# A change to a kernel

A Trainium2 kernel in raw Bass. Each change is traced through the code before it is run; then its result is given, and at the end why.

## The inputs

The reference program's inputs, by name, type and shape:

~~~text
x: float32 [32, 128, 128]
cond_1024: float32 [32, 128]
L0_cond_weight: float32 [128, 128]
L1_cond_conv_b: float32 [128]
L1_cond_Wp: float32 [128, 128]
L1_cond_bp: float32 [128]
L1_cond_Ws: float32 [128, 64]
L1_cond_bs: float32 [64]
L1_cond_A_log: float32 [64]
L1_cond_dt_log: float32 [64]
L1_cond_Wo: float32 [64, 128]
L1_cond_bo: float32 [128]
L2_cond_W: float32 [128, 256]
L2_cond_b: float32 [128]
L2_cond_alpha: float32 [128]
L3_cond_Wxz: float32 [128, 128]
L3_cond_bxz: float32 [128]
L3_cond_Whz: float32 [128, 128]
L3_cond_bhz: float32 [128]
L3_cond_Wxr: float32 [128, 128]
L3_cond_bxr: float32 [128]
L3_cond_Whr: float32 [128, 128]
L3_cond_bhr: float32 [128]
L3_cond_Wxh: float32 [128, 128]
L3_cond_bxh: float32 [128]
L3_cond_Whh: float32 [128, 128]
L3_cond_bhh: float32 [128]
L3_cond_Whq: float32 [128, 128]
L3_cond_bhq: float32 [128]
~~~

## The kernel

This version passes the check below. Parts that the changes do not touch are left out, as marked.

~~~python
import concourse.bass as bass
from concourse import mybir
from contextlib import ExitStack
BATCH = 32
TIME = 128
CH = 128
N_STATE = 64
COLS = TIME * BATCH
STEPS = 4
CHUNK = STEPS * BATCH
CHUNKS = TIME // STEPS
BANK = 512
SLABS = COLS // BANK
BLOCK = 32
WINDOWS = TIME // BLOCK
WCOLS = BLOCK * BATCH
GROUPS = CH // BLOCK
ROWLEN = 2 * BLOCK
HALF_B = BATCH // 2
LEAD = 6
EPS = 1e-8
WEIGHTS = ["l0", "wp_b", "wp_c", "wpp_b", "wpp_c", "ws", "wo", "l2_h", "l2_z",
           "hr", "hz", "hh", "xr", "xz", "xh", "hq"]
VECTORS = ["conv_b", "bp_b", "bp_c", "bs", "bo", "a_log", "dt_log", "l2_b", "alpha",
           "bxr", "bhr", "bxz", "bhz", "bxh", "bhh"]
def build(nc, x, cond, weights, vectors, bhq, out):
    f32 = mybir.dt.float32
    ACT = mybir.ActivationFunctionType
    ALU = mybir.AluOpType
    ctx = ExitStack()
    with ctx:
        def sb(name, shape):
            return ctx.enter_context(nc.sbuf_tensor(name, shape, f32))
        def sem(name):
            return ctx.enter_context(nc.semaphore(name))
# ... lines 36 to 43 left out
        log_in = sb("log_in", [128, TIME * HALF_B + 2])
# ... lines 45 to 50 left out
        x2 = sb("x2", [CH, COLS])
# ... lines 52 to 63 left out
        ident = sb("ident", [128, 128])
        flip = sb("flip", [BATCH, BATCH])
        ones = sb("ones", [128, CHUNK])
        proj_b = sb("proj_b", [128, 2])
        dt_a = sb("dt_a", [128, 2])
        leak = sb("leak", [CH, 1])
        gbias = sb("gbias", [CH, 3])
        dbias = sb("dbias", [CH, 4, CH])
        warm = sb("warm", [128, 1])
        r_sb = sb("r_sb", [CH, BATCH])
        z_sb = sb("z_sb", [CH, BATCH])
        q_sb = sb("q_sb", [CH, BATCH])
        zh_sb = sb("zh_sb", [CH, BATCH])
        omz_sb = sb("omz_sb", [CH, BATCH])
        cand_sb = sb("cand_sb", [CH, BATCH])
        new_sb = sb("new_sb", [CH, BATCH])
        hid = sb("hid", [CH, 2, STEPS, BATCH])
        g_sb = sb("g_sb", [CH, BATCH])
        gx_sb = sb("gx_sb", [CH, BATCH])
        s_sb = sb("s_sb", [CH, BATCH])
        h2 = sb("h2", [CH, 2, STEPS, BATCH])
        x3 = sb("x3", [CH, 2, CHUNK])
        y_sb = sb("y_sb", [128, 2, CH])
        filt_dram = nc.dram_tensor("filt_dram", [(CH + 1) * ROWLEN], f32, kind="Internal")
        ps = ctx.enter_context(nc.psum_tensor("ps", [128, 8, BANK], f32))
        ps_r = [ps[:, 0, 0:CHUNK], ps[:, 1, 0:CHUNK]]
        ps_z = [ps[:, 2, 0:CHUNK], ps[:, 3, 0:CHUNK]]
        ps_c = [ps[:, 4, 0:CHUNK], ps[:, 5, 0:CHUNK]]
        ps_g = ps[:, 6, 0:CHUNK]
        ps_y = ps[:, 7, 0:CHUNK]
        SMALL = 7
        def w(name):
            return w_sb[:, WEIGHTS.index(name), :]
        def vec(name):
            k = VECTORS.index(name)
            return v_sb[:, k:k + 1]
        dt = soft[:, TIME * HALF_B + 1:TIME * HALF_B + 2]
        SOFT_AD = slice(TIME * HALF_B, TIME * HALF_B + 2)
        def soft_cols(j):
            return slice(j * BANK, (j + 1) * BANK)
        def bcast(t, n):
            return t[:, :].rearrange("p (o b) -> p o b", o=1).to_broadcast([CH, n, BATCH])
        def tb(t, lo, n):
            return t[:, lo:lo + n].rearrange("p (t b) -> p t b", b=BATCH)
        ld_cond, ld_w0, ld_w, ld_v, ld_bhq = (
# ... lines 109 to 111 left out
        const_ready = sem("const_ready")
# ... lines 113 to 115 left out
        norm_mm, norm_in, norm_root, norm_step = (
            sem(n) for n in ("norm_mm", "norm_in", "norm_root", "norm_step"))
        x_turned, xT_done, xs_done, l0_mm, l0_scaled, x1_done = (
            sem(n) for n in ("x_turned", "xT_done", "xs_done", "l0_mm", "l0_scaled", "x1_done"))
        win_done, conv_mm, conv_done = sem("win_done"), sem("conv_mm"), sem("conv_done")
        pb_mm, pb_done = sem("pb_mm"), sem("pb_done")
        relu_done, abs_done, exp_done, log_done, soft_done = (
            sem(n) for n in ("relu_done", "abs_done", "exp_done", "log_done", "soft_done"))
        decay_step = sem("decay_step")
        u_mm, b_mm, c_mm, u_done = sem("u_mm"), sem("b_mm"), sem("c_mm"), sem("u_done")
        c_done = sem("c_done")
        drive_done, scan_done, gated_done, y_mm, x2_done = (
            sem(n) for n in ("drive_done", "scan_done", "gated_done", "y_mm", "x2_done"))
        vec_done = sem("vec_done")
        pre_g, pre_sig, pre_gx, pre_s, pre_h = (
            sem(n) for n in ("pre_g", "pre_sig", "pre_gx", "pre_s", "pre_h"))
        r_ready, z_ready, c_ready, g_ready = (
            sem(n) for n in ("r_ready", "z_ready", "c_ready", "g_ready"))
        r_sig, z_sig, c_tanh, g_sig, h2_done = (
            sem(n) for n in ("r_sig", "z_sig", "c_tanh", "g_sig", "h2_done"))
        q_done, zh_done, omz_done, new_done, hid_done, gx_done, s_done = (
            sem(n) for n in ("q_done", "zh_done", "omz_done", "new_done", "hid_done", "gx_done",
                             "s_done"))
        x3_done, y_ready, y_done = sem("x3_done"), sem("y_ready"), sem("y_done")
        out_sent = [sem("out_sent_even"), sem("out_sent_odd")]
# ... lines 141 to 143 left out
        def _(sp_eng):
            sp_eng.dma_start(cond_nat[:, :], cond).then_inc(ld_cond, 16)
            x_v = x.rearrange("b (c s) d -> s b c d", s=STEPS)
            hc = CHUNKS // 2
            for half in range(2):
                for s in range(STEPS):
                    sp_eng.dma_start(x_nat[s * BATCH:(s + 1) * BATCH, half * hc:(half + 1) * hc, :],
                                     x_v[s, :, half * hc:(half + 1) * hc, :]).then_inc(ld_x[half], 16)
            sp_eng.wait_ge(filt_done, 2)
            sp_eng.dma_start(filt_dram[0:CH * ROWLEN].rearrange("(d m) -> d m", m=ROWLEN),
                             filt[:, :]).then_inc(st_filt, 16)
            sp_eng.dma_start(filt_dram[CH * ROWLEN:(CH + 1) * ROWLEN].rearrange("(o m) -> o m", o=1),
                             filt_end[:, :]).then_inc(st_filt, 16)
            sp_eng.wait_ge(st_filt, 32)
            for g in range(GROUPS):
                src = bass.AP(filt_dram, g * BLOCK * ROWLEN, [[1, BLOCK], [1, BLOCK * ROWLEN]])
                sp_eng.dma_start(toep[g * BLOCK:(g + 1) * BLOCK, :, :]
                                 .rearrange("p d m -> p (d m)"), src).then_inc(ld_toep, 16)
            sp_eng.dma_start(w_sb[:, 1:, :], weights[:, 1:, :]).then_inc(ld_w, 16)
            sp_eng.dma_start(bhq_rows[:, :], bhq.rearrange("(o n) -> o n", o=1)
                             .to_broadcast([128, CH])).then_inc(ld_bhq, 16)
            def send(pair, par, c):
                sp_eng.wait_ge(y_done, c + 1)
                sp_eng.dma_start(out_v[bass.ds(c, 1), :, :, :].rearrange("o s b d -> (o s) b d"),
                                 y_sb[:, par, :]).then_inc(out_sent[par], 16)
            with sp_eng.Fori(0, CHUNKS // 2) as pair:
                send(pair, 0, pair * 2)
                send(pair, 1, pair * 2 + 1)
            for par in range(2):
                sp_eng.wait_ge(out_sent[par], 16 * CHUNKS // 2)
        @block.gpsimd
        def _(pool):
            nc.gpsimd.memset(ident[:, :], 0.0).then_inc(const_ready, 1)
            nc.gpsimd.memset(flip[:, :], 0.0).then_inc(const_ready, 1)
            pool.wait_ge(const_ready, 2)
            nc.gpsimd.affine_select(out=ident[:, :], in_=ident[:, :], compare_op=ALU.not_equal,
                                    fill=1.0, base=0, pattern=[[-1, 128]],
                                    channel_multiplier=1).then_inc(const_ready, 1)
            nc.gpsimd.affine_select(out=flip[:, :], in_=flip[:, :], compare_op=ALU.not_equal,
                                    fill=1.0, base=1 - BATCH, pattern=[[1, BATCH]],
                                    channel_multiplier=1).then_inc(const_ready, 1)
            nc.gpsimd.memset(filt[:, :], 0.0).then_inc(const_ready, 1)
            nc.gpsimd.memset(filt_end[:, :], 0.0).then_inc(const_ready, 1)
            nc.gpsimd.memset(ones[:, :], 1.0).then_inc(const_ready, 1)
            nc.gpsimd.memset(decay_t[:, :, :], 1.0).then_inc(const_ready, 1)
            pool.wait_ge(const_ready, 8)
            nc.gpsimd.memset(decay_t[:, :, 0:1], 0.0).then_inc(const_ready, 1)
        @block.scalar
        def _(act):
            act.dma_start(w_sb[:, 0, :], weights[:, 0, :]).then_inc(ld_w0, 16)
            act.dma_start(v_sb[:, :], vectors).then_inc(ld_v, 16)
            act.wait_ge(norm_in, 1)
            nc.scalar.activation(norm[:, 1, :], norm[:, 0, :], ACT.Sqrt).then_inc(norm_root, 1)
            for q in range(SLABS):
                act.wait_ge(x_turned, q + 1)
                nc.scalar.activation(xT[:, q * BANK:(q + 1) * BANK], ps[:, q % 2, :],
                                     ACT.Copy).then_inc(xT_done, 1)
            def soft_start(cols, v, bias, count):
                nc.scalar.activation(soft[:, cols], v, ACT.Relu, bias=bias).then_inc(relu_done, 1)
                nc.scalar.activation(log_in[:, cols], v, ACT.Abs, bias=bias).then_inc(abs_done, 1)
                act.wait_ge(abs_done, count)
                nc.scalar.activation(log_in[:, cols], log_in[:, cols], ACT.Exp,
                                     scale=-1.0).then_inc(exp_done, 1)
            act.wait_ge(ld_v, 16)
            k = VECTORS.index("a_log")
            soft_start(SOFT_AD, v_sb[:, k:k + 2], 0.0, 1)
            act.wait_ge(pb_done, 2)
            for j in range(WINDOWS):
                base = 4 * (j % 2)
                act.wait_ge(b_mm, j + 1)
                soft_start(soft_cols(j), ps[:, base + 1, :], proj_b[:, 0:1], j + 2)
                act.wait_ge(c_mm, j + 1)
                nc.scalar.activation(gate_c[:, j * BLOCK:(j + 1) * BLOCK, :], ps[:, base + 2, :]
                                     .rearrange("p (t b) -> p t b", b=HALF_B), ACT.Tanh,
                                     bias=proj_b[:, 1:2]).then_inc(c_done, 1)
            act.wait_ge(exp_done, WINDOWS + 1)
            for cols in [SOFT_AD] + [soft_cols(j) for j in range(WINDOWS)]:
                nc.scalar.activation(log_in[:, cols], log_in[:, cols], ACT.Ln,
                                     bias=ones[:, 0:1]).then_inc(log_done, 1)
            nc.scalar.activation(warm[:, :], ones[:, 0:1], ACT.Sigmoid)
            for t in range(LEAD):
                act.wait_ge(pre_g, t + 1)
                nc.scalar.activation(g_sb[:, :], ps_g[:, (t % STEPS) * BATCH:(t % STEPS + 1) * BATCH],
                                     ACT.Sigmoid).then_inc(pre_sig, 1)
                act.wait_ge(pre_s, t + 1)
                nc.scalar.activation(h2[:, t // STEPS % 2, t % STEPS, :], s_sb[:, :],
                                     ACT.Tanh).then_inc(pre_h, 1)
            def step(n, k8, l2):
                par, k = k8 // STEPS, k8 % STEPS
                here = slice(k * BATCH, (k + 1) * BATCH)
                par2, k2 = (k8 + LEAD) // STEPS % 2, (k8 + LEAD) % STEPS
                act.wait_ge(r_ready, n)
                nc.scalar.activation(r_sb[:, :], ps_r[par][:, here], ACT.Sigmoid).then_inc(r_sig, 1)
                act.wait_ge(z_ready, n)
                nc.scalar.activation(z_sb[:, :], ps_z[par][:, here], ACT.Sigmoid).then_inc(z_sig, 1)
                if l2:
                    act.wait_ge(g_ready, n)
                    nc.scalar.activation(g_sb[:, :], ps_g[:, k2 * BATCH:(k2 + 1) * BATCH],
                                         ACT.Sigmoid).then_inc(g_sig, 1)
                act.wait_ge(c_ready, n)
                nc.scalar.activation(cand_sb[:, :], ps_c[par][:, here], ACT.Tanh).then_inc(c_tanh, 1)
                if l2:
                    act.wait_ge(s_done, n)
                    nc.scalar.activation(h2[:, par2, k2, :], s_sb[:, :], ACT.Tanh).then_inc(h2_done, 1)
            pairs = CHUNKS // 2
            with act.Fori(0, pairs - 1) as pair:
                for k8 in range(2 * STEPS):
                    step(pair * (2 * STEPS) + (k8 + 1), k8, True)
            for k8 in range(2 * STEPS):
                step((pairs - 1) * 2 * STEPS + k8 + 1, k8, k8 < 2 * STEPS - LEAD)
        @block.vector
        def _(dve):
            dve.wait_ge(cond_turned, 2)
            dve.wait_ge(const_ready, 6)
            nc.vector.tensor_copy(filt[:, BLOCK - 1:2 * BLOCK - 1],
                                  ps[:, SMALL, BATCH:2 * BATCH]).then_inc(filt_done, 2)
            nc.vector.tensor_copy(condT[:, :], ps[:, SMALL, 0:BATCH]).then_inc(ys_done, 1)
            nc.vector.tensor_scalar(ysT[:, :], ps[:, SMALL, 0:BATCH], float(CH) ** -0.5, None,
                                    ALU.mult).then_inc(ys_done, 1)
            dve.wait_ge(ys_done, 2)
            nc.vector.tensor_tensor(ys_sq[:, :], ysT[:, :], ysT[:, :], ALU.mult).then_inc(sq_done, 1)
            dve.wait_ge(ld_w0, 16)
            nc.vector.tensor_tensor(w0_sq[:, :], w("l0"), w("l0"), ALU.mult).then_inc(sq_done, 1)
            dve.wait_ge(norm_mm, 1)
            nc.vector.tensor_scalar(norm[:, 0, :], ps[:, SMALL, 2 * BATCH:3 * BATCH], EPS, None,
# ... lines 269 to 285 left out
            def finish_x1(q):
                lo = q * BANK
                dve.wait_ge(l0_mm, q + 1)
                nc.vector.tensor_tensor(tb(x1, lo, BANK), ps[:, 2 + q % 2, :]
                                        .rearrange("p (t b) -> p t b", b=BATCH),
                                        bcast(dmod, slab_t), ALU.mult).then_inc(l0_scaled, 1)
                dve.wait_ge(l0_scaled, q + 1)
                nc.vector.tensor_tensor(x1[:, lo:lo + BANK], x1[:, lo:lo + BANK],
                                        xT[:, lo:lo + BANK], ALU.add).then_inc(x1_done, 1)
            for q in range(SLABS):
                lo = q * BANK
                dve.wait_ge(xT_done, q + 1)
                nc.vector.tensor_tensor(tb(xs, lo, BANK), tb(xT, lo, BANK), bcast(ysT, slab_t),
                                        ALU.mult).then_inc(xs_done, 1)
                if q > 0:
                    finish_x1(q - 1)
            finish_x1(SLABS - 1)
            for j in range(WINDOWS):
                dve.wait_ge(x1_done, (j + 1) * SLABS // WINDOWS)
                nc.vector.transpose(
                    x1_win[:, :, j, :].rearrange("p d b -> p b d"),
                    tb(x1, j * WCOLS, WCOLS)[:, ::-1, :].rearrange("p t b -> p b t")
                ).then_inc(win_done, 1)
            dve.wait_ge(ld_v, 16)
            dve.wait_ge(const_ready, 9)
            nc.vector.tensor_scalar(leak[:, :], vec("alpha"), -1.0, 1.0, ALU.mult,
                                    ALU.add).then_inc(vec_done, 1)
            for k, gate in enumerate(("r", "z", "h")):
                nc.vector.tensor_tensor(gbias[:, k:k + 1], vec("bx" + gate), vec("bh" + gate),
                                        ALU.add).then_inc(vec_done, 1)
            dve.wait_ge(vec_done, 4)
            for k in range(3):
                nc.vector.tensor_scalar(dbias[:, k, :], ident[:, :], gbias[:, k:k + 1], None,
                                        ALU.mult).then_inc(vec_done, 1)
            nc.vector.tensor_scalar(dbias[:, 3, :], ident[:, :], vec("l2_b"), None,
                                    ALU.mult).then_inc(vec_done, 1)
            dve.wait_ge(pb_mm, 2)
            nc.vector.tensor_tensor(proj_b[:, 0:1], ps[:, SMALL, 96:97], vec("bp_b"),
                                    ALU.add).then_inc(pb_done, 1)
            nc.vector.tensor_tensor(proj_b[:, 1:2], ps[:, SMALL, 97:98], vec("bp_c"),
                                    ALU.add).then_inc(pb_done, 1)
            for h in range(2):
                dve.wait_ge(conv_mm, h + 1)
# ... lines 329 to 332 left out
                        src[:, jj, :, :]).then_inc(conv_done, 1)
            for j in range(WINDOWS):
                dve.wait_ge(u_mm, j + 1)
                nc.vector.tensor_copy(u_sb[:, soft_cols(j)], ps[:, 4 * (j % 2), :]).then_inc(u_done, 1)
            dve.wait_ge(log_done, 1)
            nc.vector.tensor_tensor(soft[:, SOFT_AD], soft[:, SOFT_AD], log_in[:, SOFT_AD],
                                    ALU.add).then_inc(soft_done, 1)
            dve.wait_ge(soft_done, 1)
            nc.vector.tensor_tensor(dt_a[:, 0:1], soft[:, SOFT_AD.start:SOFT_AD.start + 1], dt,
                                    ALU.mult).then_inc(decay_step, 1)
            dve.wait_ge(decay_step, 1)
            nc.vector.tensor_scalar(dt_a[:, 1:2], dt_a[:, 0:1], -1.0, 1.0, ALU.mult,
                                    ALU.add).then_inc(decay_step, 1)
            dve.wait_ge(decay_step, 2)
            nc.vector.tensor_scalar(decay_t[:, :, :], decay_t[:, :, :], dt_a[:, 1:2], None,
                                    ALU.mult).then_inc(decay_step, 1)
            for j in range(WINDOWS):
                dve.wait_ge(log_done, j + 2)
                nc.vector.tensor_tensor(soft[:, soft_cols(j)], soft[:, soft_cols(j)],
                                        log_in[:, soft_cols(j)], ALU.add).then_inc(soft_done, 1)
                dve.wait_ge(soft_done, j + 2)
                nc.vector.scalar_tensor_tensor(
                    out=drive[:, :, j * BLOCK:(j + 1) * BLOCK].rearrange("p b t -> p t b"),
                    in0=u_sb[:, soft_cols(j)].rearrange("p (t b) -> p t b", b=HALF_B),
                    scalar=vec("bs"),
                    in1=soft[:, soft_cols(j)].rearrange("p (t b) -> p t b", b=HALF_B),
                    op0=ALU.add, op1=ALU.mult).then_inc(drive_done, 1)
            dve.wait_ge(drive_done, WINDOWS)
            dve.wait_ge(decay_step, 3)
            nc.vector.tensor_tensor_scan(state[:, :, :].rearrange("p b t -> p (b t)"),
                                         decay_t[:, :, :].rearrange("p b t -> p (b t)"),
                                         drive[:, :, :].rearrange("p b t -> p (b t)"),
                                         0.0, ALU.mult, ALU.add).then_inc(scan_done, 1)
            dve.wait_ge(scan_done, 1)
            dve.wait_ge(c_done, WINDOWS)
            for j in range(WINDOWS):
                ts = slice(j * BLOCK, (j + 1) * BLOCK)
# ... lines 370 to 373 left out
            for j in range(WINDOWS):
                dve.wait_ge(y_mm, 2 * (j + 1))
                for hb in range(2):
                    cols = slice(hb * HALF_B, (hb + 1) * HALF_B)
                    nc.vector.scalar_tensor_tensor(
                        out=tb(x2, j * WCOLS, WCOLS)[:, :, cols],
                        in0=ps[:, 2 + hb + 4 * (j % 2), :].rearrange("p (t b) -> p t b", b=HALF_B),
                        scalar=vec("bo"), in1=tb(x1, j * WCOLS, WCOLS)[:, :, cols],
                        op0=ALU.add, op1=ALU.add).then_inc(x2_done, 1)
            dve.wait_ge(ys_done, 2)
            nc.vector.tensor_copy(h2[:, 1, STEPS - 1, :], condT[:, :]).then_inc(pre_h, 1)
            nc.vector.tensor_copy(hid[:, 1, STEPS - 1, :], condT[:, :]).then_inc(hid_done, 1)
            dve.wait_ge(pre_h, 1)
            dve.wait_ge(x2_done, 2 * WINDOWS)
            for t in range(LEAD):
                dve.wait_ge(pre_sig, t + 1)
                nc.vector.tensor_tensor(gx_sb[:, :], g_sb[:, :], x2[:, t * BATCH:(t + 1) * BATCH],
                                        ALU.mult).then_inc(pre_gx, 1)
                dve.wait_ge(pre_gx, t + 1)
                nc.vector.scalar_tensor_tensor(
                    out=s_sb[:, :], in0=h2[:, (t - 1) // STEPS % 2, (t - 1) % STEPS, :],
                    scalar=leak[:, :], in1=gx_sb[:, :], op0=ALU.mult, op1=ALU.add
                ).then_inc(pre_s, 1)
                if t % STEPS == STEPS - 1:
                    c = t // STEPS
                    dve.wait_ge(pre_h, t + 2)
                    nc.vector.tensor_tensor(x3[:, c % 2, :], x2[:, c * CHUNK:(c + 1) * CHUNK],
                                            h2[:, c % 2, :, :].rearrange("p s b -> p (s b)"),
                                            ALU.add).then_inc(x3_done, 1)
            dve.wait_ge(ld_bhq, 16)
            dve.wait_ge(hid_done, 1)
            def send_y(c, par, sent):
                if not isinstance(sent, int) or sent > 0:
                    dve.wait_ge(out_sent[par], sent)
                dve.wait_ge(y_ready, c + 1)
                nc.vector.tensor_tensor(y_sb[:, par, :], ps_y, bhq_rows[:, :],
                                        ALU.add).then_inc(y_done, 1)
            def step(n, t_off, k8, l2, out_chunk, out_count):
                par, k = k8 // STEPS, k8 % STEPS
                prev = hid[:, (k8 - 1) // STEPS % 2, (k8 - 1) % STEPS, :]
                t2 = k8 + LEAD
                par2, k2 = t2 // STEPS % 2, t2 % STEPS
                prev2 = h2[:, (t2 - 1) // STEPS % 2, (t2 - 1) % STEPS, :]
                dve.wait_ge(r_sig, n)
                nc.vector.tensor_tensor(q_sb[:, :], r_sb[:, :], prev, ALU.mult).then_inc(q_done, 1)
                dve.wait_ge(z_sig, n)
                nc.vector.tensor_tensor(zh_sb[:, :], z_sb[:, :], prev, ALU.mult).then_inc(zh_done, 1)
                nc.vector.tensor_scalar(omz_sb[:, :], z_sb[:, :], -1.0, 1.0, ALU.mult,
                                        ALU.add).then_inc(omz_done, 1)
                if l2:
                    dve.wait_ge(g_sig, n)
                    col = t_off + (k8 + LEAD) * BATCH
                    nc.vector.tensor_tensor(gx_sb[:, :], g_sb[:, :], x2[:, bass.ds(col, BATCH)],
                                            ALU.mult).then_inc(gx_done, 1)
                    dve.wait_ge(gx_done, n)
                    nc.vector.scalar_tensor_tensor(out=s_sb[:, :], in0=prev2, scalar=leak[:, :],
                                                   in1=gx_sb[:, :], op0=ALU.mult,
                                                   op1=ALU.add).then_inc(s_done, 1)
                dve.wait_ge(omz_done, n)
                dve.wait_ge(c_tanh, n)
                nc.vector.tensor_tensor(new_sb[:, :], omz_sb[:, :], cand_sb[:, :],
                                        ALU.mult).then_inc(new_done, 1)
                dve.wait_ge(new_done, n)
                nc.vector.tensor_tensor(hid[:, par, k, :], zh_sb[:, :], new_sb[:, :],
                                        ALU.add).then_inc(hid_done, 1)
                if k == 1 and out_count is not None:
                    send_y(out_chunk, 1 - par, out_count)
                if l2 and k2 == STEPS - 1:
                    dve.wait_ge(h2_done, n)
                    lo = t_off + (k8 + LEAD - (STEPS - 1)) * BATCH
                    nc.vector.tensor_tensor(x3[:, par2, :], x2[:, bass.ds(lo, CHUNK)],
                                            h2[:, par2, :, :].rearrange("p s b -> p (s b)"),
                                            ALU.add).then_inc(x3_done, 1)
                dve.wait_ge(hid_done, n + 1)
            pairs = CHUNKS // 2
            def chunk_pair(pair, peeled, last):
                for k8 in range(2 * STEPS):
                    par = k8 // STEPS
                    out_chunk = pair * 2 + (par - 1)
                    out_count = None if peeled and par == 0 else (pair + (par - 1)) * 16
                    step(pair * (2 * STEPS) + (k8 + 1), pair * (2 * CHUNK), k8,
                         not last or k8 < 2 * STEPS - LEAD, out_chunk, out_count)
            chunk_pair(0, True, False)
            with dve.Fori(1, pairs - 1) as pair:
                chunk_pair(pair, False, False)
            chunk_pair(pairs - 1, False, True)
            send_y(CHUNKS - 1, (CHUNKS - 1) % 2, 16 * (pairs - 1))
        @block.tensor
        def _(pe):
            def mm(o, lhsT, rhs, start=True, stop=True):
                return nc.tensor.matmul(o, lhsT, rhs, start=start, stop=stop, skip_group_check=True)
            pe.wait_ge(const_ready, 4)
            pe.wait_ge(ld_cond, 16)
            nc.tensor.transpose(ps[:, SMALL, 0:BATCH], cond_nat[:, :],
                                ident[0:BATCH, 0:BATCH]).then_inc(cond_turned, 1)
            nc.tensor.transpose(ps[:, SMALL, BATCH:2 * BATCH], cond_nat[:, :],
                                flip[:, :]).then_inc(cond_turned, 1)
            pe.wait_ge(ys_done, 2)
            pe.wait_ge(sq_done, 2)
            mm(ps[:, SMALL, 2 * BATCH:3 * BATCH], w0_sq[:, :], ys_sq[:, :]).then_inc(norm_mm, 1)
            per = BANK // CHUNK
            def turn_x(q):
                if q == 0:
                    pe.wait_ge(ld_x[0], 16 * STEPS)
                if q == SLABS // 2:
                    pe.wait_ge(ld_x[1], 16 * STEPS)
                if q >= 2:
                    pe.wait_ge(xT_done, q - 1)
                for i in range(per):
                    last = nc.tensor.transpose(ps[:, q % 2, i * CHUNK:(i + 1) * CHUNK],
                                               x_nat[:, q * per + i, :], ident[:, :])
                last.then_inc(x_turned, 1)
# ... lines 486 to 540 left out
            for j in range(WINDOWS):
                if j == 0:
                    pe.wait_ge(c_done, WINDOWS)
                    pe.wait_ge(gated_done, WINDOWS)
                if j >= 2:
                    pe.wait_ge(x2_done, 2 * (j - 1))
# ... lines 547 to 550 left out
                       ).then_inc(y_mm, 1)
            DIAG = {"r": 0, "z": 1, "h": 2, "g": 3}
            def bias(o, gate):
                return mm(o, dbias[:, DIAG[gate], :], ones[:, :], stop=False)
            def project(o, name, rhs):
                return mm(o, w(name), rhs, start=False)
            def at_step(o, k):
                return o[:, k * BATCH:(k + 1) * BATCH]
            pe.wait_ge(vec_done, 8)
            pe.wait_ge(x2_done, 2 * WINDOWS)
            for t in range(LEAD):
                if t % STEPS == 0:
                    if t:
                        pe.wait_ge(pre_sig, t)
                    bias(ps_g, "g")
                    project(ps_g, "l2_z", x2[:, t * BATCH:t * BATCH + CHUNK])
                pe.wait_ge(pre_h, t + 1)
                project(at_step(ps_g, t % STEPS), "l2_h",
                        h2[:, (t - 1) // STEPS % 2, (t - 1) % STEPS, :]).then_inc(pre_g, 1)
                if t == STEPS:
                    pe.wait_ge(x3_done, 1)
                    for gate, o in (("r", ps_r), ("z", ps_z), ("h", ps_c)):
                        bias(o[0], gate)
                        project(o[0], "x" + gate, x3[:, 0, :])
            pe.wait_ge(hid_done, 1)
            h_init = hid[:, 1, STEPS - 1, :]
            project(at_step(ps_r[0], 0), "hr", h_init).then_inc(r_ready, 1)
            project(at_step(ps_z[0], 0), "hz", h_init).then_inc(z_ready, 1)
            pe.wait_ge(pre_h, LEAD + 1)
            project(at_step(ps_g, LEAD % STEPS), "l2_h",
                    h2[:, (LEAD - 1) // STEPS % 2, (LEAD - 1) % STEPS, :]).then_inc(g_ready, 1)
            def fill(slot, pair, par, first, last_chunk, no_l2):
                nxt = 1 - par
                if slot == 1 and not first:
                    mm(ps_y, x3[:, nxt, :], ident[:, :], start=False).then_inc(y_ready, 1)
                if last_chunk:
                    return
                if slot == 2:
                    bias(ps_r[nxt], "r")
                if slot == 3:
                    bias(ps_z[nxt], "z")
                if slot == 4 and not no_l2:
                    pe.wait_ge(g_sig, pair * (2 * STEPS) + (par * STEPS + 2))
                    bias(ps_g, "g")
                if slot == 5 and not no_l2:
                    lo = pair * (2 * CHUNK) + (par + 2) * CHUNK
                    project(ps_g, "l2_z", x2[:, bass.ds(lo, CHUNK)])
                if slot == 6:
                    bias(ps_c[nxt], "h")
                if slot == 7:
                    pe.wait_ge(x3_done, pair * 2 + (par + 2))
                    project(ps_r[nxt], "xr", x3[:, nxt, :])
                if slot == 8:
                    project(ps_z[nxt], "xz", x3[:, nxt, :])
                if slot == 9:
                    project(ps_c[nxt], "xh", x3[:, nxt, :])
            def step(pair, k8, peeled, last):
                par, k = k8 // STEPS, k8 % STEPS
                n = pair * (2 * STEPS) + (k8 + 1)
                first = peeled and par == 0
                last_chunk = last and par == 1
                no_l2 = last
                nxt8 = (k8 + 1) % (2 * STEPS)
                npar, nk = nxt8 // STEPS, nxt8 % STEPS
                if last and k8 == 2 * STEPS - 1:
                    pe.wait_ge(q_done, n)
                    project(at_step(ps_c[par], k), "hh", q_sb[:, :]).then_inc(c_ready, 1)
                    return
                pe.wait_ge(q_done, n)
                project(at_step(ps_c[par], k), "hh", q_sb[:, :]).then_inc(c_ready, 1)
                for slot in {0: (1, 2), 1: (4, 5), 2: (7, 8), 3: (9,)}[k]:
                    fill(slot, pair, par, first, last_chunk, no_l2)
                pe.wait_ge(zh_done, n)
                project(at_step(ps_r[npar], nk), "hr", zh_sb[:, :])
                pe.wait_ge(new_done, n)
                project(at_step(ps_r[npar], nk), "hr", new_sb[:, :]).then_inc(r_ready, 1)
                pe.wait_ge(hid_done, n + 1)
                project(at_step(ps_z[npar], nk), "hz", hid[:, par, k, :]).then_inc(z_ready, 1)
                t2 = k8 + 1 + LEAD
                if not last or k8 + 1 < 2 * STEPS - LEAD:
                    pe.wait_ge(h2_done, n)
                    project(at_step(ps_g, t2 % STEPS), "l2_h",
                            h2[:, (t2 - 1) // STEPS % 2, (t2 - 1) % STEPS, :]).then_inc(g_ready, 1)
                if k < STEPS - 1:
                    fill({0: 3, 1: 6, 2: 10}[k], pair, par, first, last_chunk, no_l2)
                else:
                    if not first:
                        pe.wait_ge(y_done, pair * 2 + par)
                    mm(ps_y, hid[:, par, :, :].rearrange("p s b -> p (s b)"), w("hq"), stop=False)
            pairs = CHUNKS // 2
# ... lines 641 to 652 left out
def kernel(**inputs):
# ... lines 654 to 689 left out
    args = [nc.dram_tensor(k, a.shape, mybir.dt.from_np(a.dtype), kind="ExternalInput").ap()
            for k, a in arrays.items()]
    out = nc.dram_tensor("out", i["x"].shape, mybir.dt.float32, kind="ExternalOutput").ap()
# ... lines 693 to 696 left out
~~~

## The check

Each version is built for the chip and then run in the instruction-level simulator with its race detector on. The run must end, and the outputs must be finite and agree with the reference within bounds. A version can fail by a data race, a semaphore race, a deadlock, NaN or inf, wrong values, a read of memory that it has not written, or a refusal by the build. The simulator fills memory that was never written with NaN and refuses most reads of bytes that still belong to an earlier tile. The race detector takes semaphore waits and drains, with what follows from them, as order. Queue order serves between TensorE's matmuls and transposes, except in the row-tile case below; on another engine it does not order a compute instruction's write after an earlier compute instruction's read, whatever the distance. It also counts as data races, when nothing orders them, two engines on one PSUM bank and 32-partition quadrant, reads included; two matmuls from different row tiles of one tiling mode into one bank and quadrant; and two Pool instructions in which different Q7 cores both read or both write the same 16 partitions, the cores being counted from each operand's start partition. A wait on an engine's compute instruction covers its earlier compute instructions. Most reads of SBUF or PSUM bytes last written under another tensor's name are refused, padding included.

## Change 1, to the kernel above

~~~diff
--- before.py
+++ after.py
@@ -70,6 +70,8 @@
         gbias = sb("gbias", [CH, 3])
         dbias = sb("dbias", [CH, 4, CH])
         warm = sb("warm", [128, 1])
+        half = sb("half", [128, 1])
+        halved = sb("halved", [CH, 2, CH])
         r_sb = sb("r_sb", [CH, BATCH])
         z_sb = sb("z_sb", [CH, BATCH])
         q_sb = sb("q_sb", [CH, BATCH])
@@ -119,8 +121,8 @@
             sem(n) for n in ("x_turned", "xT_done", "xs_done", "l0_mm", "l0_scaled", "x1_done"))
         win_done, conv_mm, conv_done = sem("win_done"), sem("conv_mm"), sem("conv_done")
         pb_mm, pb_done = sem("pb_mm"), sem("pb_done")
-        relu_done, abs_done, exp_done, log_done, soft_done = (
-            sem(n) for n in ("relu_done", "abs_done", "exp_done", "log_done", "soft_done"))
+        relu_done, abs_done, tanh_done, log_done, soft_done = (
+            sem(n) for n in ("relu_done", "abs_done", "tanh_done", "log_done", "soft_done"))
         decay_step = sem("decay_step")
         u_mm, b_mm, c_mm, u_done = sem("u_mm"), sem("b_mm"), sem("c_mm"), sem("u_done")
         c_done = sem("c_done")
@@ -170,7 +172,7 @@
                 send(pair, 0, pair * 2)
                 send(pair, 1, pair * 2 + 1)
             for par in range(2):
-                sp_eng.wait_ge(out_sent[par], 16 * CHUNKS // 2)
+                sp_eng.wait_ge(out_sent[par], 16 * (CHUNKS // 2 + par))
         @block.gpsimd
         def _(pool):
             nc.gpsimd.memset(ident[:, :], 0.0).then_inc(const_ready, 1)
@@ -185,8 +187,9 @@
             nc.gpsimd.memset(filt[:, :], 0.0).then_inc(const_ready, 1)
             nc.gpsimd.memset(filt_end[:, :], 0.0).then_inc(const_ready, 1)
             nc.gpsimd.memset(ones[:, :], 1.0).then_inc(const_ready, 1)
+            nc.gpsimd.memset(half[:, :], 0.5).then_inc(const_ready, 1)
             nc.gpsimd.memset(decay_t[:, :, :], 1.0).then_inc(const_ready, 1)
-            pool.wait_ge(const_ready, 8)
+            pool.wait_ge(const_ready, 9)
             nc.gpsimd.memset(decay_t[:, :, 0:1], 0.0).then_inc(const_ready, 1)
         @block.scalar
         def _(act):
@@ -202,8 +205,8 @@
                 nc.scalar.activation(soft[:, cols], v, ACT.Relu, bias=bias).then_inc(relu_done, 1)
                 nc.scalar.activation(log_in[:, cols], v, ACT.Abs, bias=bias).then_inc(abs_done, 1)
                 act.wait_ge(abs_done, count)
-                nc.scalar.activation(log_in[:, cols], log_in[:, cols], ACT.Exp,
-                                     scale=-1.0).then_inc(exp_done, 1)
+                nc.scalar.activation(log_in[:, cols], log_in[:, cols], ACT.Tanh,
+                                     scale=0.5).then_inc(tanh_done, 1)
             act.wait_ge(ld_v, 16)
             k = VECTORS.index("a_log")
             soft_start(SOFT_AD, v_sb[:, k:k + 2], 0.0, 1)
@@ -216,35 +219,38 @@
                 nc.scalar.activation(gate_c[:, j * BLOCK:(j + 1) * BLOCK, :], ps[:, base + 2, :]
                                      .rearrange("p (t b) -> p t b", b=HALF_B), ACT.Tanh,
                                      bias=proj_b[:, 1:2]).then_inc(c_done, 1)
-            act.wait_ge(exp_done, WINDOWS + 1)
+            act.wait_ge(tanh_done, WINDOWS + 1)
             for cols in [SOFT_AD] + [soft_cols(j) for j in range(WINDOWS)]:
                 nc.scalar.activation(log_in[:, cols], log_in[:, cols], ACT.Ln,
-                                     bias=ones[:, 0:1]).then_inc(log_done, 1)
-            nc.scalar.activation(warm[:, :], ones[:, 0:1], ACT.Sigmoid)
+                                     scale=0.5, bias=half[:, 0:1]).then_inc(log_done, 1)
+            nc.scalar.activation(warm[:, :], ones[:, 0:1], ACT.Tanh)
             for t in range(LEAD):
                 act.wait_ge(pre_g, t + 1)
                 nc.scalar.activation(g_sb[:, :], ps_g[:, (t % STEPS) * BATCH:(t % STEPS + 1) * BATCH],
-                                     ACT.Sigmoid).then_inc(pre_sig, 1)
+                                     ACT.Tanh, scale=0.5).then_inc(pre_sig, 1)
                 act.wait_ge(pre_s, t + 1)
                 nc.scalar.activation(h2[:, t // STEPS % 2, t % STEPS, :], s_sb[:, :],
-                                     ACT.Tanh).then_inc(pre_h, 1)
+                                     ACT.Tanh, scale=0.5).then_inc(pre_h, 1)
             def step(n, k8, l2):
                 par, k = k8 // STEPS, k8 % STEPS
                 here = slice(k * BATCH, (k + 1) * BATCH)
                 par2, k2 = (k8 + LEAD) // STEPS % 2, (k8 + LEAD) % STEPS
                 act.wait_ge(r_ready, n)
-                nc.scalar.activation(r_sb[:, :], ps_r[par][:, here], ACT.Sigmoid).then_inc(r_sig, 1)
+                nc.scalar.activation(r_sb[:, :], ps_r[par][:, here], ACT.Tanh,
+                                     scale=0.5).then_inc(r_sig, 1)
                 act.wait_ge(z_ready, n)
-                nc.scalar.activation(z_sb[:, :], ps_z[par][:, here], ACT.Sigmoid).then_inc(z_sig, 1)
+                nc.scalar.activation(z_sb[:, :], ps_z[par][:, here], ACT.Tanh,
+                                     scale=0.5).then_inc(z_sig, 1)
                 if l2:
                     act.wait_ge(g_ready, n)
                     nc.scalar.activation(g_sb[:, :], ps_g[:, k2 * BATCH:(k2 + 1) * BATCH],
-                                         ACT.Sigmoid).then_inc(g_sig, 1)
+                                         ACT.Tanh, scale=0.5).then_inc(g_sig, 1)
                 act.wait_ge(c_ready, n)
                 nc.scalar.activation(cand_sb[:, :], ps_c[par][:, here], ACT.Tanh).then_inc(c_tanh, 1)
                 if l2:
                     act.wait_ge(s_done, n)
-                    nc.scalar.activation(h2[:, par2, k2, :], s_sb[:, :], ACT.Tanh).then_inc(h2_done, 1)
+                    nc.scalar.activation(h2[:, par2, k2, :], s_sb[:, :], ACT.Tanh,
+                                         scale=0.5).then_inc(h2_done, 1)
             pairs = CHUNKS // 2
             with act.Fori(0, pairs - 1) as pair:
                 for k8 in range(2 * STEPS):
@@ -307,8 +313,8 @@
                     tb(x1, j * WCOLS, WCOLS)[:, ::-1, :].rearrange("p t b -> p b t")
                 ).then_inc(win_done, 1)
             dve.wait_ge(ld_v, 16)
-            dve.wait_ge(const_ready, 9)
-            nc.vector.tensor_scalar(leak[:, :], vec("alpha"), -1.0, 1.0, ALU.mult,
+            dve.wait_ge(const_ready, 10)
+            nc.vector.tensor_scalar(leak[:, :], vec("alpha"), -2.0, 2.0, ALU.mult,
                                     ALU.add).then_inc(vec_done, 1)
             for k, gate in enumerate(("r", "z", "h")):
                 nc.vector.tensor_tensor(gbias[:, k:k + 1], vec("bx" + gate), vec("bh" + gate),
@@ -319,6 +325,10 @@
                                         ALU.mult).then_inc(vec_done, 1)
             nc.vector.tensor_scalar(dbias[:, 3, :], ident[:, :], vec("l2_b"), None,
                                     ALU.mult).then_inc(vec_done, 1)
+            dve.wait_ge(ld_w, 16)
+            for k, name in enumerate(("hr", "hh")):
+                nc.vector.tensor_scalar(halved[:, k, :], w(name), 0.5, None,
+                                        ALU.mult).then_inc(vec_done, 1)
             dve.wait_ge(pb_mm, 2)
             nc.vector.tensor_tensor(proj_b[:, 0:1], ps[:, SMALL, 96:97], vec("bp_b"),
                                     ALU.add).then_inc(pb_done, 1)
@@ -336,7 +346,7 @@
                 nc.vector.tensor_copy(u_sb[:, soft_cols(j)], ps[:, 4 * (j % 2), :]).then_inc(u_done, 1)
             dve.wait_ge(log_done, 1)
             nc.vector.tensor_tensor(soft[:, SOFT_AD], soft[:, SOFT_AD], log_in[:, SOFT_AD],
-                                    ALU.add).then_inc(soft_done, 1)
+                                    ALU.subtract).then_inc(soft_done, 1)
             dve.wait_ge(soft_done, 1)
             nc.vector.tensor_tensor(dt_a[:, 0:1], soft[:, SOFT_AD.start:SOFT_AD.start + 1], dt,
                                     ALU.mult).then_inc(decay_step, 1)
@@ -349,7 +359,7 @@
             for j in range(WINDOWS):
                 dve.wait_ge(log_done, j + 2)
                 nc.vector.tensor_tensor(soft[:, soft_cols(j)], soft[:, soft_cols(j)],
-                                        log_in[:, soft_cols(j)], ALU.add).then_inc(soft_done, 1)
+                                        log_in[:, soft_cols(j)], ALU.subtract).then_inc(soft_done, 1)
                 dve.wait_ge(soft_done, j + 2)
                 nc.vector.scalar_tensor_tensor(
                     out=drive[:, :, j * BLOCK:(j + 1) * BLOCK].rearrange("p b t -> p t b"),
@@ -387,8 +397,9 @@
             dve.wait_ge(x2_done, 2 * WINDOWS)
             for t in range(LEAD):
                 dve.wait_ge(pre_sig, t + 1)
-                nc.vector.tensor_tensor(gx_sb[:, :], g_sb[:, :], x2[:, t * BATCH:(t + 1) * BATCH],
-                                        ALU.mult).then_inc(pre_gx, 1)
+                nc.vector.scalar_tensor_tensor(
+                    out=gx_sb[:, :], in0=g_sb[:, :], scalar=1.0, in1=x2[:, t * BATCH:(t + 1) * BATCH],
+                    op0=ALU.add, op1=ALU.mult).then_inc(pre_gx, 1)
                 dve.wait_ge(pre_gx, t + 1)
                 nc.vector.scalar_tensor_tensor(
                     out=s_sb[:, :], in0=h2[:, (t - 1) // STEPS % 2, (t - 1) % STEPS, :],
@@ -401,7 +412,7 @@
                                             h2[:, c % 2, :, :].rearrange("p s b -> p (s b)"),
                                             ALU.add).then_inc(x3_done, 1)
             dve.wait_ge(ld_bhq, 16)
-            dve.wait_ge(hid_done, 1)
+            nc.vector.memset(y_sb[:, 1, :], 0.0).then_inc(out_sent[1], 16)
             def send_y(c, par, sent):
                 if not isinstance(sent, int) or sent > 0:
                     dve.wait_ge(out_sent[par], sent)
@@ -415,27 +426,32 @@
                 par2, k2 = t2 // STEPS % 2, t2 % STEPS
                 prev2 = h2[:, (t2 - 1) // STEPS % 2, (t2 - 1) % STEPS, :]
                 dve.wait_ge(r_sig, n)
-                nc.vector.tensor_tensor(q_sb[:, :], r_sb[:, :], prev, ALU.mult).then_inc(q_done, 1)
+                dve.wait_ge(hid_done, n)
+                nc.vector.scalar_tensor_tensor(out=q_sb[:, :], in0=r_sb[:, :], scalar=1.0, in1=prev,
+                                               op0=ALU.add, op1=ALU.mult).then_inc(q_done, 1)
                 dve.wait_ge(z_sig, n)
-                nc.vector.tensor_tensor(zh_sb[:, :], z_sb[:, :], prev, ALU.mult).then_inc(zh_done, 1)
-                nc.vector.tensor_scalar(omz_sb[:, :], z_sb[:, :], -1.0, 1.0, ALU.mult,
+                nc.vector.scalar_tensor_tensor(out=zh_sb[:, :], in0=z_sb[:, :], scalar=1.0, in1=prev,
+                                               op0=ALU.add, op1=ALU.mult).then_inc(zh_done, 1)
+                nc.vector.tensor_scalar(omz_sb[:, :], z_sb[:, :], -0.5, 0.5, ALU.mult,
                                         ALU.add).then_inc(omz_done, 1)
                 if l2:
                     dve.wait_ge(g_sig, n)
                     col = t_off + (k8 + LEAD) * BATCH
-                    nc.vector.tensor_tensor(gx_sb[:, :], g_sb[:, :], x2[:, bass.ds(col, BATCH)],
-                                            ALU.mult).then_inc(gx_done, 1)
+                    nc.vector.scalar_tensor_tensor(
+                        out=gx_sb[:, :], in0=g_sb[:, :], scalar=1.0, in1=x2[:, bass.ds(col, BATCH)],
+                        op0=ALU.add, op1=ALU.mult).then_inc(gx_done, 1)
                     dve.wait_ge(gx_done, n)
                     nc.vector.scalar_tensor_tensor(out=s_sb[:, :], in0=prev2, scalar=leak[:, :],
                                                    in1=gx_sb[:, :], op0=ALU.mult,
                                                    op1=ALU.add).then_inc(s_done, 1)
+                dve.wait_ge(c_tanh, n)
                 dve.wait_ge(omz_done, n)
-                dve.wait_ge(c_tanh, n)
                 nc.vector.tensor_tensor(new_sb[:, :], omz_sb[:, :], cand_sb[:, :],
                                         ALU.mult).then_inc(new_done, 1)
                 dve.wait_ge(new_done, n)
-                nc.vector.tensor_tensor(hid[:, par, k, :], zh_sb[:, :], new_sb[:, :],
-                                        ALU.add).then_inc(hid_done, 1)
+                nc.vector.scalar_tensor_tensor(out=hid[:, par, k, :], in0=zh_sb[:, :], scalar=0.5,
+                                               in1=new_sb[:, :], op0=ALU.mult,
+                                               op1=ALU.add).then_inc(hid_done, 1)
                 if k == 1 and out_count is not None:
                     send_y(out_chunk, 1 - par, out_count)
                 if l2 and k2 == STEPS - 1:
@@ -444,20 +460,19 @@
                     nc.vector.tensor_tensor(x3[:, par2, :], x2[:, bass.ds(lo, CHUNK)],
                                             h2[:, par2, :, :].rearrange("p s b -> p (s b)"),
                                             ALU.add).then_inc(x3_done, 1)
-                dve.wait_ge(hid_done, n + 1)
             pairs = CHUNKS // 2
             def chunk_pair(pair, peeled, last):
                 for k8 in range(2 * STEPS):
                     par = k8 // STEPS
                     out_chunk = pair * 2 + (par - 1)
-                    out_count = None if peeled and par == 0 else (pair + (par - 1)) * 16
+                    out_count = None if peeled and par == 0 else pair * 16
                     step(pair * (2 * STEPS) + (k8 + 1), pair * (2 * CHUNK), k8,
                          not last or k8 < 2 * STEPS - LEAD, out_chunk, out_count)
             chunk_pair(0, True, False)
             with dve.Fori(1, pairs - 1) as pair:
                 chunk_pair(pair, False, False)
             chunk_pair(pairs - 1, False, True)
-            send_y(CHUNKS - 1, (CHUNKS - 1) % 2, 16 * (pairs - 1))
+            send_y(CHUNKS - 1, 1, 16 * pairs)
         @block.tensor
         def _(pe):
             def mm(o, lhsT, rhs, start=True, stop=True):
@@ -554,9 +569,13 @@
                 return mm(o, dbias[:, DIAG[gate], :], ones[:, :], stop=False)
             def project(o, name, rhs):
                 return mm(o, w(name), rhs, start=False)
+            def project_twice(o, name, rhs):
+                return mm(o, halved[:, ("hr", "hh").index(name), :], rhs, start=False)
+            def keep_streaming(o):
+                return mm(o, ident[:, :], ones[:, :])
             def at_step(o, k):
                 return o[:, k * BATCH:(k + 1) * BATCH]
-            pe.wait_ge(vec_done, 8)
+            pe.wait_ge(vec_done, 10)
             pe.wait_ge(x2_done, 2 * WINDOWS)
             for t in range(LEAD):
                 if t % STEPS == 0:
@@ -567,6 +586,8 @@
                 pe.wait_ge(pre_h, t + 1)
                 project(at_step(ps_g, t % STEPS), "l2_h",
                         h2[:, (t - 1) // STEPS % 2, (t - 1) % STEPS, :]).then_inc(pre_g, 1)
+                for _ in range(2):
+                    mm(ps[:, 7, :], w("l2_z"), x2[:, 0:BANK])
                 if t == STEPS:
                     pe.wait_ge(x3_done, 1)
                     for gate, o in (("r", ps_r), ("z", ps_z), ("h", ps_c)):
@@ -583,6 +604,13 @@
                 nxt = 1 - par
                 if slot == 1 and not first:
                     mm(ps_y, x3[:, nxt, :], ident[:, :], start=False).then_inc(y_ready, 1)
+                elif slot > 9 or last_chunk or slot == 1 or (slot in (4, 5) and no_l2):
+                    if slot > 9 and not last_chunk:
+                        if not first:
+                            pe.wait_ge(y_done, pair * 2 + par)
+                        keep_streaming(ps_y)
+                    else:
+                        keep_streaming(ps_c[nxt])
                 if last_chunk:
                     return
                 if slot == 2:
@@ -614,14 +642,14 @@
                 npar, nk = nxt8 // STEPS, nxt8 % STEPS
                 if last and k8 == 2 * STEPS - 1:
                     pe.wait_ge(q_done, n)
-                    project(at_step(ps_c[par], k), "hh", q_sb[:, :]).then_inc(c_ready, 1)
+                    project_twice(at_step(ps_c[par], k), "hh", q_sb[:, :]).then_inc(c_ready, 1)
                     return
                 pe.wait_ge(q_done, n)
-                project(at_step(ps_c[par], k), "hh", q_sb[:, :]).then_inc(c_ready, 1)
-                for slot in {0: (1, 2), 1: (4, 5), 2: (7, 8), 3: (9,)}[k]:
+                project_twice(at_step(ps_c[par], k), "hh", q_sb[:, :]).then_inc(c_ready, 1)
+                for slot in {0: (1, 2), 1: (4, 5), 2: (7, 8), 3: (9, 10)}[k]:
                     fill(slot, pair, par, first, last_chunk, no_l2)
                 pe.wait_ge(zh_done, n)
-                project(at_step(ps_r[npar], nk), "hr", zh_sb[:, :])
+                project_twice(at_step(ps_r[npar], nk), "hr", zh_sb[:, :])
                 pe.wait_ge(new_done, n)
                 project(at_step(ps_r[npar], nk), "hr", new_sb[:, :]).then_inc(r_ready, 1)
                 pe.wait_ge(hid_done, n + 1)
~~~

### Trace

1. The diff, in order.
   - New `half` (128x1) and `halved` (CH,2,CH).
   - `exp_done` is renamed `tanh_done`.
   - SP's final wait becomes `16 * (CHUNKS // 2 + par)`.
   - Pool gains a memset of `half`, and its wait goes from 8 to 9.
   - ACT: softplus goes through Tanh and Ln, gates are Tanh at scale 0.5, and the h2 Tanh gets scale 0.5.
   - DVE setup: `const_ready` 10, `leak` doubled, `halved` filled on `vec_done`, two subtracts.
   - DVE prelude: gx fused; `hid_done` wait replaced by a memset of `y_sb[:, 1, :]` that adds 16 to `out_sent[1]`.
   - DVE step: q, zh, omz, gx and hid rewritten, the `hid_done` wait moved, new `send_y` counts.
   - PE: `project_twice`, `keep_streaming`, `vec_done` 10, warm matmuls into bank 7, filler into `ps_c[nxt]` (banks 4, 5) and `ps_y` (bank 7).

2. `const_ready`. Two memsets give 2, two selects 4, filt 5, filt_end 6, ones 7, half 8, decay_t 9. Pool waits for 9, and the zero column makes 10. DVE's `wait_ge(const_ready, 10)` matches; its 6 still means filt_end. Does ACT read `half` before it is written? The Ln comes after `act.wait_ge(pb_done, 2)`, and `pb_done` is raised on DVE after its wait for 10. The write precedes the read. The name `half` in SP's loop is local to that function.

3. `vec_done`. leak 1, gbias 3, dbias 3, dbias[3] 1, halved 2: total 10, which PE awaits before any `project_twice`. The `halved` reads follow `dve.wait_ge(ld_w, 16)`. Could that stop DVE from something SP needs first? SP waits for `filt_done` 2, raised at the top of DVE, and its own `st_filt`; then it issues the weights. No cycle. Operands are SBUF f32, all starting at partition 0; growth is about 1 KiB.

4. Softplus. t = tanh(|v|/2), and 0.5t + 0.5 = sigmoid(|v|), whose Ln is -log(1+exp(-|v|)). Relu minus that is softplus. The argument of Ln lies in [0.5, 1], so no inf. The Ln pass waits for `tanh_done` 5, the number of its writes (WINDOWS+1 = 5).

5. Gates.
   - gx = (tanh+1)*x2 is twice the old value, leak is 2-2·alpha, so s doubles and Tanh at 0.5 restores h2. The LEAD steps and main steps both use this form.
   - q = 2·r·prev meets halved hh.
   - zh = 2·z·prev meets halved hr.
   - omz = 0.5-0.5·tanh = 1-z.
   - hid = 0.5·zh + new is the old value.
   - `new_sb` and `h_init` keep the full hr, and hz gets hid. Everything agrees.

6. Does moving the `hid_done` wait lose an order on DVE? Step n waits `hid_done` n before q and zh read `prev`. The initial copy gives 1, serving step 1; step 1's write gives 2, serving step 2; the last, step 128, waits for 128. That wait covers earlier DVE instructions, so the zh_sb and gx_sb readers of the former step are finished before rewriting, as is omz's reader. PE's read of zh_sb is before `r_ready`, hence before `r_sig`. PE's read of q_sb is before `c_ready`, hence before `c_tanh`, which DVE awaited. ACT's read of s_sb in step n precedes its g activation of n+1 in its order, and `g_sig` is awaited. All closed.

7. `out_sent[1]`. The memset raises it to 16. Pair 0, par 0 sends nothing; pair 0, par 1 sends chunk 0 with count 0, an int, so no wait. Pair 1, par 0 sends chunk 1 to buffer 1 and waits 16: the memset alone can give it, since SP sends chunk 1 only after `y_done` 2. It also orders the memset before the overwrite. Pair 8, par 0 sends chunk 15 and waits 128: memset plus chunks 1 to 13 (7 DMAs) = 128. Pair 8, par 1 sends chunk 16 and waits 128: chunks 0 to 14, 8 DMAs. The last call sends 31 and waits 256: memset plus 15 DMAs. SP ends at 256 and 272. All exact.

8. Could a mixed increment make a semaphore race there? Each next DMA on that buffer is issued only after a `y_done` that follows the wait covering all earlier ones, so two DMAs never fill one wait. The Trainium skill's DMA page does advise a dedicated semaphore that is 0 at first DMA use, and here it is 16. Every wait counts that 16, so the arithmetic holds; the possibility that a builder objects remains a small residue.

9. Warm matmuls write all 512 columns of bank 7 from `x2[:, 0:BANK]`. The last readers of bank 7 are DVE's x2 additions (j odd, hb=1, bank 7), and PE has waited `x2_done` 2*WINDOWS, which covers the x2 write too. `ps_g` is bank 6, so neither ACT nor a zero region is touched.

10. `keep_streaming(ps_y)`, slot 10, at k=2 and k=3. For `first` there is no reader yet. Otherwise PE waits `y_done` pair*2+par. At pair 0, par 1 that is 1: DVE's send of chunk 0 at k=1. At pair 15, par 0 it is 30: chunk 29. Does it deadlock? The send needs `y_ready` from slot 1 at k=0, earlier on PE, plus SP's older DMA. No cycle. The hid matmul at k=3 starts with `start=True` after both fillers, so the junk is overwritten.

11. `keep_streaming(ps_c[nxt])`.
    - First chunk, slot 1: bank 5, whose softplus readers on ACT precede `c_done` WINDOWS, awaited by PE. Slot 6 restarts it with bias.
    - Pair 15, par 0, slots 4 and 5: bank 5, with slot 6 still to come in the same k=1. Chunk 29's tanh reads precede DVE's hid, awaited by PE.
    - Last chunk: nxt=0, bank 4, whose last tanh was at k8=3; PE waited that step's `hid_done`, which follows `c_tanh`. ACT now reads bank 5 only, a different bank. At k=0 the slot-1 matmul is kept, so `y_ready` keeps its count.
    
    No accumulation in progress is cleared. The final y matmuls are partly left out.

12. Nothing found fails. The riskiest new access is the filler into bank 7 beside DVE's read in `send_y`, closed by `pe.wait_ge(y_done, pair * 2 + par)`. Second is the preset `out_sent[1]`, closed by the counts in step 7. The forecast is a pass.

Verdict before the run: it passes the check (chance of passing: 87 in 100).

### Result

The version passed the check.

## Why change 1 passed

A near version failed with a data race:

~~~text
PsumBankConflict: PSUM bank conflict (core 0): DVE READ(ps) and the earlier PE WRITE(ps) both use PSUM bank 7, partitions 0-31, and nothing orders them: the earlier instruction is PE instruction #1591 and engine DVE is only synchronized with PE instructions through #1589.
Prior Instruction I-1971 :  PE Matmult out=[dt.float32@ps_set+3712:[[4096, 128], [1, 128]]] in=[dt.float32@ones_set:[[128, 128], [1, 128]], dt.float32@ident_set:[[128, 128], [1, 128]]] start_tensor_calc=True stop_tensor_calc=True tile_size=(128, 128) tile_position=(0, 0) 
[cut]
~~~

From that version to this one (the hunks that bear on the fault; 4 others are left out):

~~~diff
--- before.py
+++ after.py
@@ -572,6 +572,6 @@
             def project_twice(o, name, rhs):
                 return mm(o, halved[:, ("hr", "hh").index(name), :], rhs, start=False)
-            def keep_streaming():
-                return mm(ps[:, 7, CHUNK:2 * CHUNK], ident[:, :], ones[:, :])
+            def keep_streaming(o):
+                return mm(o, ident[:, :], ones[:, :])
             def at_step(o, k):
                 return o[:, k * BATCH:(k + 1) * BATCH]
@@ -606,5 +606,10 @@
                     mm(ps_y, x3[:, nxt, :], ident[:, :], start=False).then_inc(y_ready, 1)
                 elif slot > 9 or last_chunk or slot == 1 or (slot in (4, 5) and no_l2):
-                    keep_streaming()
+                    if slot > 9 and not last_chunk:
+                        if not first:
+                            pe.wait_ge(y_done, pair * 2 + par)
+                        keep_streaming(ps_y)
+                    else:
+                        keep_streaming(ps_c[nxt])
                 if last_chunk:
                     return
~~~

The weakest place is PSUM bank 7. There `send_y` has DVE read `ps_y`, while PE issues filler matmuls that only keep it busy.

The near version's `keep_streaming()` wrote `ps[:, 7, CHUNK:2 * CHUNK]`. Those columns are disjoint from `ps_y`, but the bank is the same: the message's offset 3712 is 7 * 512 + 128. In the last pair, slots 4 and 5 issued it at k=1, right after the `hh` matmul, with no wait for the `ps_y` read that DVE makes in `send_y` in that same step. The message reports a DVE read and PE instruction #1591 on bank 7, with DVE synchronized only through #1589. It does not print the DVE line; the `ps_y` read in `send_y` is the likely one.

The deciding rule is that two engines conflict by bank and 32-partition quadrant, not by column. The message applies it, and the Trainium skill's PSUM page states it.

The passing version places `pe.wait_ge(y_done, pair * 2 + par)` before `keep_streaming(ps_y)`, so the previous chunk's read is finished. For pair 0, par 1 the value is 1, which is chunk 0; for pair 15, par 0 it is 30, which is chunk 29.

The other fillers, those of slots 4 and 5 among them, go to `ps_c[nxt]`, and by the code this move is what removes the reported conflict: slot 10 already comes after PE's wait on the `q_done` of k=2, which DVE raises after `send_y`. That bank's last tanh read lies behind a `hid_done` that PE has awaited, or, in the first chunk, its softplus read lies behind `c_done`. The next `ps_y` group begins with `start=True`, so filler data is overwritten.

On a chip. No chip run of this version is shown, and a pass in the simulator leaves that open.

The trace in hindsight. The forecast was right. Step 11 decided it, by covering the `ps_c[nxt]` fillers; step 10 found the `y_done` wait and recounted its values 1 and 30 correctly.

One statement is false. Step 11 says "ACT now reads bank 5 only"; in the last chunk ACT reads banks 1, 3 and 5, through `ps_r[1]`, `ps_z[1]` and `ps_c[1]`. None is bank 4, so the conclusion stands.

Step 8's residue over the preset `out_sent[1]` is settled for the build and simulator only. Step 11 noted that the final y matmuls are partly left out, and rested nothing on them.

To carry over. When dummy matmuls are added to keep PE busy, check every other engine's reads of the whole target bank and quadrant, not only of the columns written, and find the wait that puts the last read before each filler.
